# First sample's two adapter matmuls taken straight in fp32, with double-buffered raw W1/W2 staging, renumbered split counters and a reordered prologue and scalar-engine step

A Trainium2 kernel in raw Bass, reviewed for correctness before it was run.

## The reference

~~~python
import numpy as np
import jax
import jax.numpy as jnp
def _softmax(x, axis=-1):
    return jax.nn.softmax(x, axis=axis)
def _gelu(x):
    return jax.nn.gelu(x, approximate=True)
def _silu(x):
    return jax.nn.silu(x)
def _sigmoid(x):
    return jax.nn.sigmoid(x)
def _layernorm(x, axis=-1, eps=1e-05):
    m = jnp.mean(x, axis=axis, keepdims=True)
    v = jnp.var(x, axis=axis, keepdims=True)
    return (x - m) / jnp.sqrt(v + eps)
def _scatter_add(tgt, idx, src, axis=0):
    return tgt.at[idx].add(src)
def _segment_sum(src, seg, n):
    return jax.ops.segment_sum(src, seg, n)
kernel_name = 'mk_cond_resid_d2_seqx_r2_54c91c'
def setup_inputs(seed: int=0):
    np.random.seed(seed)
    _w = jnp.asarray
    def _rec_inputs():
        import jax
        import jax.numpy as jnp
        _rk = jax.random.key(seed)
        x = -7.109e-05 + 0.9999 * jax.random.normal(jax.random.fold_in(_rk, 1), (8, 1024, 512), jnp.float32)
        _lenS = 1024 - jax.random.randint(jax.random.fold_in(_rk, 7), (8,), 0, max(1, 1024 // 4) + 1, jnp.int32)
        _lenS2 = 1024 - jax.random.randint(jax.random.fold_in(_rk, 8), (8,), 0, max(1, 1024 // 4) + 1, jnp.int32)
        itok_B_0_8 = jax.random.randint(jax.random.fold_in(_rk, 11), (8,), 0, 9, jnp.int32)
        itok_B_0_63 = jax.random.randint(jax.random.fold_in(_rk, 12), (8,), 0, 64, jnp.int32)
        return (x, itok_B_0_8, itok_B_0_63)
    x, itok_B_0_8, itok_B_0_63 = _rec_inputs()
    def _L0_cond_setup():
        import jax, jax.numpy as jnp
        import numpy as np
        LN_EPS = 1e-05
        key = jax.random.key(seed)
        ks = jax.random.split(key, 8)
        B, S, H, A, L = (32, 1024, 512, 128, 10)
        return {'hidden_states': jax.random.normal(ks[0], (B, S, H), dtype=jnp.float32), 'language_ids': jax.random.randint(ks[1], (B,), 0, L, dtype=jnp.int64), 'W1': jax.random.normal(ks[2], (L, H, A), dtype=jnp.float32) * (1.0 / np.sqrt(H)), 'b1': jnp.zeros((L, A), dtype=jnp.float32), 'W2': jax.random.normal(ks[3], (L, A, H), dtype=jnp.float32) * (1.0 / np.sqrt(A)), 'b2': jnp.zeros((L, H), dtype=jnp.float32), 'gamma': jnp.ones((L, H), dtype=jnp.float32), 'beta': jnp.zeros((L, H), dtype=jnp.float32)}
    _L0_cond_all = _L0_cond_setup()
    _L0_cond_in = {k: v for k, v in _L0_cond_all.items() if k in ('W1', 'b1', 'W2', 'b2', 'gamma', 'beta')}
    del _L0_cond_all
    def _L1_cond_setup():
        import jax, jax.numpy as jnp
        import numpy as np
        NUM_CATEGORIES = 64
        INPUT_DIM = 512
        HIDDEN_DIM = 512
        B = 128
        S = 64
        key = jax.random.key(seed)
        kx, kc, kw = jax.random.split(key, 3)
        x = jax.random.normal(kx, (B, S, INPUT_DIM), dtype=jnp.float32)
        cat_ids = jax.random.randint(kc, (B,), 0, NUM_CATEGORIES, dtype=jnp.int32)
        W = 0.02 * jax.random.normal(kw, (NUM_CATEGORIES, INPUT_DIM, HIDDEN_DIM), dtype=jnp.float32)
        b = jnp.zeros((NUM_CATEGORIES, HIDDEN_DIM), dtype=jnp.float32)
        return {'x': x, 'cat_ids': cat_ids, 'W': W, 'b': b}
    _L1_cond_all = _L1_cond_setup()
    _L1_cond_in = {k: v for k, v in _L1_cond_all.items() if k in ('W', 'b')}
    del _L1_cond_all
    return {'x': x, 'itok_B_0_8': itok_B_0_8, 'itok_B_0_63': itok_B_0_63, 'L0_cond_W1': _L0_cond_in['W1'], 'L0_cond_b1': _L0_cond_in['b1'], 'L0_cond_W2': _L0_cond_in['W2'], 'L0_cond_b2': _L0_cond_in['b2'], 'L0_cond_gamma': _L0_cond_in['gamma'], 'L0_cond_beta': _L0_cond_in['beta'], 'L1_cond_W': _L1_cond_in['W'], 'L1_cond_b': _L1_cond_in['b']}
def reference(x, itok_B_0_8, itok_B_0_63, L0_cond_W1, L0_cond_b1, L0_cond_W2, L0_cond_b2, L0_cond_gamma, L0_cond_beta, L1_cond_W, L1_cond_b):
    import jax
    import jax.numpy as jnp
    def _L0_cond_ref(hidden_states, language_ids, W1, b1, W2, b2, gamma, beta):
        import jax, jax.numpy as jnp
        import numpy as np
        LN_EPS = 1e-05
        w1 = W1[language_ids]
        w2 = W2[language_ids]
        h = jnp.einsum('bsh,bha->bsa', hidden_states, w1) + b1[language_ids][:, None, :]
        h = jax.nn.relu(h)
        adapted = jnp.einsum('bsa,bah->bsh', h, w2) + b2[language_ids][:, None, :]
        x = hidden_states + adapted
        mean = jnp.mean(x, axis=-1, keepdims=True)
        var = jnp.mean(jnp.square(x - mean), axis=-1, keepdims=True)
        normed = (x - mean) * jax.lax.rsqrt(var + LN_EPS)
        return normed * gamma[language_ids][:, None, :] + beta[language_ids][:, None, :]
    def _L1_cond_ref(x, cat_ids, W, b):
        import jax, jax.numpy as jnp
        import numpy as np
        NUM_CATEGORIES = 64
        INPUT_DIM = 512
        HIDDEN_DIM = 512
        B = 128
        S = 64
        selected_W = W[cat_ids]
        selected_b = b[cat_ids]
        out = jnp.einsum('bsd,bdh->bsh', x, selected_W) + selected_b[:, None, :]
        return out
    x = x + _L0_cond_ref(x, itok_B_0_8, L0_cond_W1, L0_cond_b1, L0_cond_W2, L0_cond_b2, L0_cond_gamma, L0_cond_beta)
    x = x + _L1_cond_ref(x, itok_B_0_63, L1_cond_W, L1_cond_b)
    return x
_drawn_inputs = setup_inputs
def setup_inputs(seed=0):
    import zlib
    import numpy as np
    out = dict(_drawn_inputs(seed))
    spreads = {'L0_cond_b1': (0.0, 0.1),
     'L0_cond_b2': (0.0, 0.1),
     'L0_cond_gamma': (1.0, 0.2),
     'L0_cond_beta': (0.0, 0.1),
     'L1_cond_b': (0.0, 0.1)}
    factors = {}
    for name, (base, spread) in spreads.items():
        noise = np.random.default_rng([zlib.crc32(name.encode()), seed]).standard_normal(out[name].shape)
        drawn = base * np.exp(spread * noise) if base else spread * noise
        out[name] = jnp.asarray(drawn.astype(out[name].dtype))
    for name, factor in factors.items():
        out[name] = (out[name] * factor).astype(out[name].dtype)
    return out
~~~

## The kernel before

This version passed the check below.

~~~python
from contextlib import ExitStack
import concourse.bass as bass
from concourse import mybir
P = 128
def cond_resid_kernel(nc, x_rows, x_cols, l0_ids, l1_ids, w1_all, w2_all, b2_all, b1_cols,
                      ln_cols, w_all, b_cols, out_cols):
    f32, f32r, i32 = mybir.dt.float32, mybir.dt.float32r, mybir.dt.int32
    ALU = mybir.AluOpType
    ACT = mybir.ActivationFunctionType
    ds = bass.ds
    SAMPLES = l0_ids.shape[1]
    D = x_rows.shape[1]
    A = w1_all.shape[1]
    KC = D // P
    BLOCK = KC
    NB = BLOCK * P
    TILES = x_rows.shape[0] // P
    PER = TILES // SAMPLES
    BLOCKS = TILES // BLOCK
    assert A == P and NB == 512 and D == 512 and PER == 2 * BLOCK
    EPS = 1e-05
    LOAD_COLS, LOAD_ROWS = 10, 6
    XHI, XLO, UP = 7, 6, 5
    BIAS_ROWS = 3
    DOWN = 0
    NORM = -1
    TURN = -4
    MERGE = -5
    OUT = -9
    FINISH = -10
    FIRST, LAST = -XHI, TILES - 1 - FINISH
    DVE_H_SPLITS = 2
    WARM_UPS = 20
    def there(i):
        return 0 <= i < TILES
    with ExitStack() as ctx:
        def sb(name, shape, dt=f32):
            return ctx.enter_context(nc.sbuf_tensor(name, shape, dt))
        def ps(name):
            return ctx.enter_context(nc.psum_tensor(name, [P, 512], f32))
        def sem(name):
            return ctx.enter_context(nc.semaphore(name))
        XC, XR, WR, OS = 16, 8, 8, 4
        xT = sb("xT", [P, XC, NB])
        xrow = sb("xrow", [P, XR, D])
        xT_hi = sb("xT_hi", [P, KC, NB], f32r)
        xT_lo = sb("xT_lo", [P, KC, NB], f32r)
        hT = sb("hT", [P, 2, NB])
        hT_hi = sb("hT_hi", [P, 2, NB], f32r)
        hT_lo = sb("hT_lo", [P, 2, NB], f32r)
        y = sb("y", [P, WR, D])
        x1T_hi = sb("x1T_hi", [P, WR, NB], f32r)
        x1T_lo = sb("x1T_lo", [P, WR, NB], f32r)
        out_sb = sb("out_sb", [P, OS, NB])
        w1 = sb("w1", [P, KC, A])
        w2 = sb("w2", [P, D])
        w = sb("w", [P, KC, D])
        w1_hi = sb("w1_hi", [P, 2, KC, A], f32r)
        w1_lo = sb("w1_lo", [P, 2, KC, A], f32r)
        w2_hi = sb("w2_hi", [P, 2, D], f32r)
        w2_lo = sb("w2_lo", [P, 2, D], f32r)
        w_hi = sb("w_hi", [P, 2, KC, D], f32r)
        w_lo = sb("w_lo", [P, 2, KC, D], f32r)
        b2_rows = sb("b2_rows", [P, 2, D])
        b1 = sb("b1", [P, SAMPLES])
        gamma_beta = sb("gamma_beta", [P, SAMPLES, 2 * KC])
        b = sb("b", [P, SAMPLES, KC])
        ident = sb("ident", [P, P])
        ids0 = sb("ids0", [1, SAMPLES], i32)
        ids1 = sb("ids1", [1, SAMPLES], i32)
        eps = sb("eps", [P, 1])
        table = sb("table", [P, 1])
        stats = sb("stats", [P, WR, 6])
        mean_var = sb("mean_var", [P, WR, 2])
        std = sb("std", [P, WR])
        neg_half_var = sb("neg_half_var", [P, WR])
        rstd0 = sb("rstd0", [P, WR])
        newton = sb("newton", [P, WR])
        rstd = sb("rstd", [P, WR])
        shift = sb("shift", [P, WR])
        h_ps = [ps(f"h_ps{k}") for k in range(2)]
        down_ps = [ps(f"down_ps{k}") for k in range(2)]
        turn_ps = [ps(f"turn_ps{k}") for k in range(2)]
        out_ps = [ps(f"out_ps{k}") for k in range(2)]
        first_cols_in = [sem(f"first_cols_in{k}") for k in range(KC)]
        cols_in = [sem(f"cols_in{k}") for k in range(XC // 2)]
        rows_in = [sem(f"rows_in{k}") for k in range(XR // 2)]
        stored = [sem(f"stored{k}") for k in range(OS)]
        ids0_in, ids1_in = sem("ids0_in"), sem("ids1_in")
        w1_in, w2_in, w_in = sem("w1_in"), sem("w2_in"), sem("w_in")
        b2_in = [sem(f"b2_in{k}") for k in range(2)]
        b1_in = [sem(f"b1_in{m}") for m in range(SAMPLES)]
        gamma_beta_in = [sem(f"gamma_beta_in{m}") for m in range(SAMPLES)]
        b_in = [sem(f"b_in{m}") for m in range(SAMPLES)]
        up_done, down_done, turn_done, out_done = (sem(n) for n in ("up_done", "down_done", "turn_done", "out_done"))
        xhi_done, xlo_done = sem("xhi_done"), sem("xlo_done")
        relu_done, hhi_done, hlo_done = sem("relu_done"), sem("hhi_done"), sem("hlo_done")
        rowbias_done, y_done = sem("rowbias_done"), sem("y_done")
        stats_done, mean_var_done, std_done, rstd0_done, newton_done, rstd_done, shift_done, norm_done = (
            sem(n) for n in ("stats_done", "mean_var_done", "std_done", "rstd0_done", "newton_done", "rstd_done",
                             "shift_done", "norm_done"))
        merge_done, x1hi_done, x1lo_done, final_done = (
            sem(n) for n in ("merge_done", "x1hi_done", "x1lo_done", "final_done"))
        w1hi_done, w1lo_done, w2hi_done, w2lo_done, diag_done, whi_done, wlo_done = (
            sem(n) for n in ("w1hi_done", "w1lo_done", "w2hi_done", "w2lo_done", "diag_done", "whi_done", "wlo_done"))
        ident_zero, ident_done, eps_done = (sem(n) for n in ("ident_zero", "ident_done", "eps_done"))
        def wait_cols(engine, i):
            if i < KC:
                engine.wait_ge(first_cols_in[i], 16)
            else:
                pair, slots = i // 2, XC // 2
                before = 0 if pair % slots < KC // 2 else 1
                engine.wait_ge(cols_in[pair % slots], 16 * (pair // slots + before))
        block = ctx.enter_context(nc.Block())
        @block.sync
        def _(sp):
            row0 = {0: sp.value_load(l0_ids[0:1, 0:1], min_val=0, max_val=w1_all.shape[0] // D - 1)}
            row1 = {}
            def l0_row(m, rows):
                if m not in row0:
                    if m == 1:
                        sp.wait_ge(ids0_in, 16)
                    row0[m] = sp.value_load(ids0[0:1, m:m + 1], min_val=0, max_val=w1_all.shape[0] // D - 1)
                return sp.snap(row0[m] * rows)
            def l1_row(m, rows):
                if m not in row1:
                    if m == 0:
                        sp.wait_ge(ids1_in, 16)
                    row1[m] = sp.value_load(ids1[0:1, m:m + 1], min_val=0, max_val=w_all.shape[0] // D - 1)
                return sp.snap(row1[m] * rows)
            def load_w1(m):
                row = l0_row(m, D)
                if m >= 1:
                    sp.wait_ge(w1lo_done, m)
                sp.dma_start(w1[:], w1_all[ds(row, D), :].rearrange("(k p) a -> p k a", p=P)).then_inc(w1_in, 16)
            def load_w2(m):
                row = l0_row(m, A)
                if m >= 1:
                    sp.wait_ge(w2lo_done, m)
                sp.dma_start(w2[:], w2_all[ds(row, A), :]).then_inc(w2_in, 16)
            def load_w(m):
                row = l1_row(m, D)
                if m >= 1:
                    sp.wait_ge(wlo_done, KC * m)
                sp.dma_start(w[:], w_all[ds(row, D), :].rearrange("(k p) n -> p k n", p=P)).then_inc(w_in, 16)
            def load_b1(m):
                row = l0_row(m, P)
                sp.dma_start(b1[:, m:m + 1], b1_cols[ds(row, P), :]).then_inc(b1_in[m], 16)
            def load_b2(m):
                row = l0_row(m, 1)
                if m >= 2:
                    sp.wait_ge(rowbias_done, PER * (m - 1))
                sp.dma_start(b2_rows[:, m % 2, :], b2_all[ds(row, 1), :].to_broadcast([P, D])
                             ).then_inc(b2_in[m % 2], 16)
            def load_gamma_beta(m):
                row = l0_row(m, P)
                sp.dma_start(gamma_beta[:, m, :], ln_cols[ds(row, P), :]).then_inc(gamma_beta_in[m], 16)
            def load_b(m):
                row = l1_row(m, P)
                sp.dma_start(b[:, m, :], b_cols[ds(row, P), :]).then_inc(b_in[m], 16)
            def load_first_cols(k):
                sp.dma_start(xT[:, k, :], x_cols[k * P:(k + 1) * P, 0:NB]).then_inc(first_cols_in[k], 16)
            def load_cols(i):
                m, half, k = i // PER, (i // BLOCK) % 2, i % KC
                if i >= XC:
                    sp.wait_ge(merge_done, i + 2 - XC)
                sp.dma_start(xT[:, i % XC:i % XC + 2, :],
                             x_cols[m * D + k * P:m * D + (k + 2) * P, half * NB:(half + 1) * NB]
                             .rearrange("(c p) n -> p c n", p=P)).then_inc(cols_in[i // 2 % (XC // 2)], 16)
            def load_rows(i):
                if i >= XR:
                    sp.wait_ge(y_done, i + 2 - XR)
                sp.dma_start(xrow[:, i % XR:i % XR + 2, :],
                             x_rows[i * P:(i + 2) * P, :].rearrange("(t p) d -> p t d", p=P)
                             ).then_inc(rows_in[i // 2 % (XR // 2)], 16)
            def store(i):
                m, half, k = i // PER, (i // BLOCK) % 2, i % KC
                sp.wait_ge(final_done, i + 1)
                sp.dma_start(out_cols[m * D + k * P:m * D + (k + 1) * P, half * NB:(half + 1) * NB],
                             out_sb[:, i % OS, :]).then_inc(stored[i % OS], 16)
            load_w1(0)
            for k in range(1, KC):
                load_first_cols(k)
            load_cols(4)
            load_b1(0)
            load_w2(0)
            load_rows(0)
            load_b2(0)
            load_cols(6)
            load_rows(2)
            load_cols(8)
            load_w1(1)
            load_rows(4)
            load_w(0)
            load_gamma_beta(0)
            load_w2(1)
            load_b1(1)
            def step(s):
                if s >= 0 and s % 2 == 0 and there(s + LOAD_COLS):
                    load_cols(s + LOAD_COLS)
                if (s + 12) % PER == 0 and 2 <= (s + 12) // PER < SAMPLES:
                    load_w1((s + 12) // PER)
                if (s + 9) % PER == 0 and 1 <= (s + 9) // PER < SAMPLES:
                    load_w2((s + 9) // PER)
                    load_b1((s + 9) // PER)
                if (s + 8) % PER == 0 and 1 <= (s + 8) // PER < SAMPLES:
                    load_b2((s + 8) // PER)
                if (s + 3) % PER == 0 and 1 <= (s + 3) // PER < SAMPLES:
                    load_gamma_beta((s + 3) // PER)
                if s >= 0 and s % 2 == 0 and there(s + LOAD_ROWS):
                    load_rows(s + LOAD_ROWS)
                if (s + 1) % PER == 0 and 1 <= (s + 1) // PER < SAMPLES:
                    load_w((s + 1) // PER)
                if s % PER == 2 and there(s):
                    load_b(s // PER)
                if there(s + FINISH):
                    store(s + FINISH)
            for s in range(0, LAST + 1):
                step(s)
            for k in range(OS):
                sp.wait_ge(stored[k], 16 * (TILES // OS))
        @block.scalar
        def _(act):
            def x_hi(i):
                wait_cols(act, i)
                if i >= KC:
                    act.wait_ge(up_done, i - KC + 1)
                nc.scalar.copy(xT_hi[:, i % KC, :], xT[:, i % XC, :]).then_inc(xhi_done, 1)
            def w1_high(m):
                act.wait_ge(w1_in, 16 * (m + 1))
                if m >= 2:
                    act.wait_ge(up_done, PER * (m - 1))
                nc.scalar.copy(w1_hi[:, m % 2], w1[:]).then_inc(w1hi_done, 1)
            def w2_high(m):
                act.wait_ge(w2_in, 16 * (m + 1))
                if m >= 2:
                    act.wait_ge(down_done, PER * (m - 1))
                nc.scalar.copy(w2_hi[:, m % 2], w2[:]).then_inc(w2hi_done, 1)
            def w_high(m, k):
                act.wait_ge(diag_done, m + 1)
                if m >= 2:
                    act.wait_ge(out_done, PER * (m - 1))
                nc.scalar.copy(w_hi[:, m % 2, k], w[:, k]).then_inc(whi_done, 1)
            def relu(blk):
                m = blk // 2
                act.wait_ge(up_done, BLOCK * (blk + 1))
                if blk % 2 == 0:
                    act.wait_ge(b1_in[m], 16)
                if blk >= 2:
                    act.wait_ge(hlo_done, blk - 1)
                nc.scalar.activation(hT[:, blk % 2, :], h_ps[blk % 2][:], ACT.Relu, bias=b1[:, m:m + 1]
                                     ).then_inc(relu_done, 1)
            def h_high(blk):
                act.wait_ge(relu_done, blk + 1)
                if blk >= 2:
                    act.wait_ge(down_done, BLOCK * (blk - 1))
                nc.scalar.copy(hT_hi[:, blk % 2, :], hT[:, blk % 2, :]).then_inc(hhi_done, 1)
            def standard(i):
                r = i % WR
                act.wait_ge(mean_var_done, i + 1)
                nc.scalar.activation(std[:, r:r + 1], mean_var[:, r, 1:2], ACT.Sqrt, bias=eps[:]
                                     ).then_inc(std_done, 1)
            def normalise(i):
                r = slice(i % WR, i % WR + 1)
                act.wait_ge(shift_done, i + 1)
                nc.scalar.activation(y[:, i % WR, :], y[:, i % WR, :], ACT.Identity, bias=shift[:, r],
                                     scale=rstd[:, r]).then_inc(norm_done, 1)
            def x1_high(i):
                beta = KC + i % KC
                act.wait_ge(merge_done, i + 1)
                if i >= WR:
                    act.wait_ge(out_done, BLOCK * (i // BLOCK - 1))
                nc.scalar.activation(x1T_hi[:, i % WR, :], turn_ps[i % 2][:], ACT.Identity,
                                     bias=gamma_beta[:, i // PER, beta:beta + 1]).then_inc(x1hi_done, 1)
            def finish(i):
                act.wait_ge(out_done, i + 1)
                if i % PER == 0:
                    act.wait_ge(b_in[i // PER], 16)
                if i >= OS:
                    act.wait_ge(stored[i % OS], 16 * (i // OS))
                nc.scalar.activation(out_sb[:, i % OS, :], out_ps[i % 2][:], ACT.Identity,
                                     bias=b[:, i // PER, i % KC:i % KC + 1]).then_inc(final_done, 1)
            def step(s):
                if there(s + FINISH):
                    finish(s + FINISH)
                if there(s + MERGE):
                    x1_high(s + MERGE)
                if there(s + NORM):
                    normalise(s + NORM)
                if there(s + XHI):
                    x_hi(s + XHI)
                if (s + UP) % BLOCK == BLOCK - 1 and there(s + UP):
                    relu((s + UP) // BLOCK)
                m, part = s // PER, s % PER
                if part == 0 and 1 <= m + 1 < SAMPLES:
                    w1_high(m + 1)
                if part == 4 and 0 <= m + 1 < SAMPLES:
                    w2_high(m + 1)
                if 2 <= part < 2 + KC and 0 <= m < SAMPLES:
                    w_high(m, part - 2)
                if (s + UP) % BLOCK == BLOCK - 1 and there(s + UP):
                    h_high((s + UP) // BLOCK)
                if there(s + DOWN):
                    standard(s + DOWN)
            nc.scalar.dma_start(xT[:, 0, :], x_cols[0:P, 0:NB]).then_inc(first_cols_in[0], 16)
            nc.scalar.dma_start(ids0[:], l0_ids).then_inc(ids0_in, 16)
            nc.scalar.dma_start(ids1[:], l1_ids).then_inc(ids1_in, 16)
            act.wait_ge(eps_done, 1)
            nc.scalar.activation(table[:], eps[:], ACT.Sqrt)
            x_hi(0)
            w1_high(0)
            for s in range(FIRST + 1, LAST + 1):
                step(s)
        @block.vector
        def _(dve):
            nc.vector.memset(eps[:], EPS).then_inc(eps_done, 1)
            def x_lo(i):
                dve.wait_ge(xhi_done, i + 1)
                nc.vector.tensor_tensor(xT_lo[:, i % KC, :], xT[:, i % XC, :],
                                        xT_hi[:, i % KC, :].bitcast(f32), ALU.subtract).then_inc(xlo_done, 1)
            def h_low(blk):
                dve.wait_ge(hhi_done, blk + 1)
                nc.vector.tensor_tensor(hT_lo[:, blk % 2, :], hT[:, blk % 2, :],
                                        hT_hi[:, blk % 2, :].bitcast(f32), ALU.subtract).then_inc(hlo_done, 1)
            def add_rows(i):
                dve.wait_ge(down_done, i + 1)
                dve.wait_ge(rowbias_done, i + 1)
                if i >= WR:
                    dve.wait_ge(turn_done, BLOCK * (i // BLOCK - 1))
                nc.vector.tensor_tensor(y[:, i % WR, :], down_ps[i % 2][:], xrow[:, i % XR, :], ALU.add
                                        ).then_inc(y_done, 1)
            def statistics(i):
                dve.wait_ge(y_done, i + 1)
                nc.vector.bn_stats(stats[:, i % WR, :], y[:, i % WR, :]).then_inc(stats_done, 1)
            def mean_variance(i):
                dve.wait_ge(stats_done, i + 1)
                nc.vector.bn_aggr(mean_var[:, i % WR, :], stats[:, i % WR, :]).then_inc(mean_var_done, 1)
            def rstd_start(i):
                r = slice(i % WR, i % WR + 1)
                dve.wait_ge(std_done, i + 1)
                nc.vector.tensor_scalar(neg_half_var[:, r], mean_var[:, i % WR, 1:2], -0.5, -0.5 * EPS,
                                        ALU.mult, ALU.add)
                nc.vector.reciprocal(rstd0[:, r], std[:, r]).then_inc(rstd0_done, 1)
            def rstd_newton(i):
                r = slice(i % WR, i % WR + 1)
                dve.wait_ge(rstd0_done, i + 1)
                nc.vector.tensor_scalar(newton[:, r], neg_half_var[:, r], rstd0[:, r], rstd0[:, r],
                                        ALU.mult, ALU.mult).then_inc(newton_done, 1)
            def rstd_end(i):
                r = slice(i % WR, i % WR + 1)
                dve.wait_ge(newton_done, i + 1)
                nc.vector.tensor_scalar(rstd[:, r], newton[:, r], 1.5, rstd0[:, r], ALU.add, ALU.mult
                                        ).then_inc(rstd_done, 1)
            def mean_shift(i):
                r = slice(i % WR, i % WR + 1)
                dve.wait_ge(rstd_done, i + 1)
                nc.vector.tensor_scalar(shift[:, r], mean_var[:, i % WR, 0:1], rstd[:, r], -1.0,
                                        ALU.mult, ALU.mult).then_inc(shift_done, 1)
            def merge(i):
                gamma = i % KC
                dve.wait_ge(turn_done, i + 1)
                if i % PER == 0:
                    dve.wait_ge(gamma_beta_in[i // PER], 16)
                nc.vector.scalar_tensor_tensor(turn_ps[i % 2][:], turn_ps[i % 2][:],
                                               gamma_beta[:, i // PER, gamma:gamma + 1],
                                               xT[:, i % XC, :], ALU.mult, ALU.add).then_inc(merge_done, 1)
            def x1_low(i):
                beta = KC + i % KC
                dve.wait_ge(x1hi_done, i + 1)
                nc.vector.scalar_tensor_tensor(x1T_lo[:, i % WR, :], turn_ps[i % 2][:],
                                               gamma_beta[:, i // PER, beta:beta + 1],
                                               x1T_hi[:, i % WR, :].bitcast(f32),
                                               ALU.add, ALU.subtract).then_inc(x1lo_done, 1)
            def step(s):
                if there(s + MERGE):
                    merge(s + MERGE)
                elif there(s + XLO):
                    x_lo(s + XLO)
                if there(s + NORM):
                    rstd_start(s + NORM)
                if there(s + NORM):
                    rstd_newton(s + NORM)
                if there(s + DOWN):
                    add_rows(s + DOWN)
                if there(s + NORM):
                    rstd_end(s + NORM)
                if there(s + MERGE):
                    x1_low(s + MERGE)
                if there(s + NORM):
                    mean_shift(s + NORM)
                if there(s + DOWN):
                    statistics(s + DOWN)
                if there(s + MERGE) and there(s + XLO):
                    x_lo(s + XLO)
                if there(s + DOWN):
                    mean_variance(s + DOWN)
                if (s + UP) % BLOCK == BLOCK - 1 and 0 <= (s + UP) // BLOCK < DVE_H_SPLITS:
                    h_low((s + UP) // BLOCK)
            for s in range(-XLO, LAST + 1):
                step(s)
        @block.gpsimd
        def _(pool):
            nc.gpsimd.memset(ident[:], 0.0).then_inc(ident_zero, 1)
            pool.wait_ge(ident_zero, 1)
            nc.gpsimd.affine_select(out=ident[:], in_=ident[:], compare_op=ALU.not_equal, fill=1.0, base=0,
                                    pattern=[[-1, P]], channel_multiplier=1).then_inc(ident_done, 1)
            def bias_rows(i):
                m = i // PER
                pool.wait_ge(rows_in[i // 2 % (XR // 2)], 16 * (i // XR + 1))
                if i % PER == 0:
                    pool.wait_ge(b2_in[m % 2], 16 * (m // 2 + 1))
                nc.gpsimd.tensor_tensor(xrow[:, i % XR, :], xrow[:, i % XR, :], b2_rows[:, m % 2, :],
                                        ALU.add).then_inc(rowbias_done, 1)
            def h_low(blk):
                pool.wait_ge(hhi_done, blk + 1)
                nc.gpsimd.tensor_tensor(hT_lo[:, blk % 2, :], hT[:, blk % 2, :],
                                        hT_hi[:, blk % 2, :].bitcast(f32), ALU.subtract).then_inc(hlo_done, 1)
            def w1_low(m):
                pool.wait_ge(w1hi_done, m + 1)
                nc.gpsimd.tensor_tensor(w1_lo[:, m % 2], w1[:], w1_hi[:, m % 2].bitcast(f32),
                                        ALU.subtract).then_inc(w1lo_done, 1)
            def w2_low(m):
                pool.wait_ge(w2hi_done, m + 1)
                nc.gpsimd.tensor_tensor(w2_lo[:, m % 2], w2[:], w2_hi[:, m % 2].bitcast(f32),
                                        ALU.subtract).then_inc(w2lo_done, 1)
            def w_diagonal(m):
                pool.wait_ge(w_in, 16 * (m + 1))
                diagonal = w[:].rearrange("p k (j c) -> p (k j) c", c=P)[:, 0:KC * KC:KC + 1, :]
                nc.gpsimd.tensor_tensor(diagonal, diagonal, ident[:].unsqueeze(1).to_broadcast([P, KC, P]),
                                        ALU.add).then_inc(diag_done, 1)
            def w_low(m, k):
                pool.wait_ge(whi_done, KC * m + k + 1)
                nc.gpsimd.tensor_tensor(w_lo[:, m % 2, k], w[:, k], w_hi[:, m % 2, k].bitcast(f32),
                                        ALU.subtract).then_inc(wlo_done, 1)
            def step(s):
                if (s + UP) % BLOCK == BLOCK - 1 and DVE_H_SPLITS <= (s + UP) // BLOCK < BLOCKS:
                    h_low((s + UP) // BLOCK)
                if there(s + BIAS_ROWS):
                    bias_rows(s + BIAS_ROWS)
                m, part = s // PER, s % PER
                if part == 0 and 1 <= m + 1 < SAMPLES:
                    w1_low(m + 1)
                if part == 4 and 0 <= m + 1 < SAMPLES:
                    w2_low(m + 1)
                if part == 1 and 0 <= m < SAMPLES:
                    w_diagonal(m)
                if 2 <= part < 2 + KC and 0 <= m < SAMPLES:
                    w_low(m, part - 2)
            pool.wait_ge(ident_done, 1)
            w1_low(0)
            for s in range(FIRST + 1, TILES):
                step(s)
        @block.tensor
        def _(pe):
            def product(out, terms, first=True, last=True):
                for n, (lhsT, rhs) in enumerate(terms):
                    mm = nc.tensor.matmul(out, lhsT, rhs, start=first and n == 0,
                                          stop=last and n == len(terms) - 1)
                return mm
            def up(i):
                k, blk, m = i % KC, i // BLOCK, i // PER
                pe.wait_ge(xlo_done, i + 1)
                if i % PER == 0:
                    pe.wait_ge(w1lo_done, m + 1)
                if k == 0 and blk >= 2:
                    pe.wait_ge(relu_done, blk - 1)
                hi, lo = w1_hi[:, m % 2, k], w1_lo[:, m % 2, k]
                product(h_ps[blk % 2][:], [(hi, xT_hi[:, k]), (lo, xT_hi[:, k]), (hi, xT_lo[:, k])],
                        first=k == 0, last=k == KC - 1).then_inc(up_done, 1)
            def first_up():
                pe.wait_ge(w1hi_done, 1)
                for k in range(KC):
                    pe.wait_ge(xlo_done, k + 1)
                    product(h_ps[0][:], [(w1_hi[:, 0, k], xT_hi[:, k]), (w1_hi[:, 0, k], xT_lo[:, k])],
                            first=k == 0, last=False)
                pe.wait_ge(w1lo_done, 1)
                for k in range(KC):
                    product(h_ps[0][:], [(w1_lo[:, 0, k], xT_hi[:, k])], first=False, last=k == KC - 1
                            ).then_inc(up_done, 1)
            def down(i):
                blk, m = i // BLOCK, i // PER
                rows = slice((i % BLOCK) * P, (i % BLOCK + 1) * P)
                if i % BLOCK == 0:
                    pe.wait_ge(hlo_done, blk + 1)
                if i % PER == 0:
                    pe.wait_ge(w2lo_done, m + 1)
                if i >= 2:
                    pe.wait_ge(y_done, i - 1)
                hi, lo = hT_hi[:, blk % 2, rows], hT_lo[:, blk % 2, rows]
                product(down_ps[i % 2][:], [(hi, w2_hi[:, m % 2]), (hi, w2_lo[:, m % 2]), (lo, w2_hi[:, m % 2])]
                        ).then_inc(down_done, 1)
            def turn(i):
                k, blk = i % KC, i // BLOCK
                if k == 0:
                    pe.wait_ge(norm_done, BLOCK * (blk + 1))
                if i >= 2:
                    pe.wait_ge(x1lo_done, i - 1)
                for t in range(BLOCK):
                    mm = nc.tensor.transpose(turn_ps[i % 2][:, t * P:(t + 1) * P],
                                             y[:, (blk * BLOCK + t) % WR, k * P:(k + 1) * P], ident[:])
                mm.then_inc(turn_done, 1)
            def out(i):
                j, blk, m = i % KC, i // BLOCK, i // PER
                if i % PER == 0:
                    pe.wait_ge(wlo_done, KC * (m + 1))
                if j == 0:
                    pe.wait_ge(x1lo_done, BLOCK * (blk + 1))
                if i >= 2:
                    pe.wait_ge(final_done, i - 1)
                cols = slice(j * P, (j + 1) * P)
                terms = []
                for k in range(KC):
                    hi, lo = w_hi[:, m % 2, k, cols], w_lo[:, m % 2, k, cols]
                    x1 = (blk * BLOCK + k) % WR
                    terms += [(hi, x1T_hi[:, x1]), (lo, x1T_hi[:, x1]), (hi, x1T_lo[:, x1])]
                product(out_ps[i % 2][:], terms).then_inc(out_done, 1)
            def step(s):
                if there(s + DOWN):
                    down(s + DOWN)
                if there(s + UP):
                    up(s + UP)
                if there(s + OUT):
                    out(s + OUT)
                if there(s + TURN):
                    turn(s + TURN)
            pe.wait_ge(ident_done, 1)
            for _ in range(WARM_UPS):
                nc.tensor.matmul(turn_ps[0][:, :P], ident[:], ident[:], start=True, stop=True)
            first_up()
            for s in range(BLOCK - UP, TILES - OUT):
                step(s)
def kernel(x, itok_B_0_8, itok_B_0_63, L0_cond_W1, L0_cond_b1, L0_cond_W2, L0_cond_b2, L0_cond_gamma,
           L0_cond_beta, L1_cond_W, L1_cond_b):
    import numpy as np
    import concourse.bacc as bacc
    from concourse.bass_utils import run_bass_kernel_spmd
    x, W1, W2, W = (np.asarray(a) for a in (x, L0_cond_W1, L0_cond_W2, L1_cond_W))
    S, R, D = x.shape
    def columns(a):
        a = np.asarray(a)
        return a.reshape(a.shape[0], -1, P).transpose(0, 2, 1).reshape(a.shape[0] * P, -1)
    arrays = {
        "x_rows": x.reshape(S * R, D),
        "x_cols": x.transpose(0, 2, 1).reshape(S * D, R),
        "l0_ids": np.asarray(itok_B_0_8).reshape(1, S),
        "l1_ids": np.asarray(itok_B_0_63).reshape(1, S),
        "w1_all": W1.reshape(-1, W1.shape[-1]),
        "w2_all": W2.reshape(-1, D),
        "b2_all": np.asarray(L0_cond_b2),
        "b1_cols": columns(L0_cond_b1),
        "ln_cols": np.concatenate([columns(L0_cond_gamma), columns(L0_cond_beta)], axis=1),
        "w_all": W.reshape(-1, D),
        "b_cols": columns(L1_cond_b),
    }
    arrays = {n: np.ascontiguousarray(a) for n, a in arrays.items()}
    nc = bacc.Bacc("TRN2", target_bir_lowering=False, num_devices=1)
    args = [nc.dram_tensor(n, a.shape, mybir.dt.from_np(a.dtype), kind="ExternalInput").ap()
            for n, a in arrays.items()]
    out = nc.dram_tensor("out_cols", (S * D, R), mybir.dt.float32, kind="ExternalOutput").ap()
    cond_resid_kernel(nc, *args, out)
    r = run_bass_kernel_spmd(nc, [arrays], core_ids=[0])
    got = r.results[0]["out_cols"]
    return np.ascontiguousarray(got.reshape(S, D, R).transpose(0, 2, 1))
~~~

## The change

The pipeline used to wait at its start for high/low splits of the first weights, columns and hidden activations. This version feeds sample 0's up and down products to the tensor engine as plain fp32 operands, so those splits begin only with sample 1 and their counters start there. Raw W1 and W2 get two slots each, so sample 1's weights can be fetched while sample 0 still reads its own. Initial loads are spread over the two hardware DMA issuers, and the scalar engine's step is reordered to serve the critical chain first.

~~~diff
--- before.py
+++ after.py
@@ -28,9 +28,8 @@
     MERGE = -5
     OUT = -9
     FINISH = -10
     FIRST, LAST = -XHI, TILES - 1 - FINISH
-    DVE_H_SPLITS = 2
     WARM_UPS = 20
     def there(i):
         return 0 <= i < TILES
     with ExitStack() as ctx:
@@ -51,10 +50,10 @@
         y = sb("y", [P, WR, D])
         x1T_hi = sb("x1T_hi", [P, WR, NB], f32r)
         x1T_lo = sb("x1T_lo", [P, WR, NB], f32r)
         out_sb = sb("out_sb", [P, OS, NB])
-        w1 = sb("w1", [P, KC, A])
-        w2 = sb("w2", [P, D])
+        w1 = sb("w1", [P, 2, KC, A])
+        w2 = sb("w2", [P, 2, D])
         w = sb("w", [P, KC, D])
         w1_hi = sb("w1_hi", [P, 2, KC, A], f32r)
         w1_lo = sb("w1_lo", [P, 2, KC, A], f32r)
         w2_hi = sb("w2_hi", [P, 2, D], f32r)
@@ -129,16 +128,20 @@
                     row1[m] = sp.value_load(ids1[0:1, m:m + 1], min_val=0, max_val=w_all.shape[0] // D - 1)
                 return sp.snap(row1[m] * rows)
             def load_w1(m):
                 row = l0_row(m, D)
-                if m >= 1:
-                    sp.wait_ge(w1lo_done, m)
-                sp.dma_start(w1[:], w1_all[ds(row, D), :].rearrange("(k p) a -> p k a", p=P)).then_inc(w1_in, 16)
+                if m == 2:
+                    sp.wait_ge(up_done, PER)
+                if m >= 3:
+                    sp.wait_ge(w1lo_done, m - 2)
+                sp.dma_start(w1[:, m % 2], w1_all[ds(row, D), :].rearrange("(k p) a -> p k a", p=P)).then_inc(w1_in, 16)
             def load_w2(m):
                 row = l0_row(m, A)
-                if m >= 1:
-                    sp.wait_ge(w2lo_done, m)
-                sp.dma_start(w2[:], w2_all[ds(row, A), :]).then_inc(w2_in, 16)
+                if m == 2:
+                    sp.wait_ge(down_done, PER)
+                if m >= 3:
+                    sp.wait_ge(w2lo_done, m - 2)
+                sp.dma_start(w2[:, m % 2], w2_all[ds(row, A), :]).then_inc(w2_in, 16)
             def load_w(m):
                 row = l1_row(m, D)
                 if m >= 1:
                     sp.wait_ge(wlo_done, KC * m)
@@ -178,22 +181,21 @@
                 sp.wait_ge(final_done, i + 1)
                 sp.dma_start(out_cols[m * D + k * P:m * D + (k + 1) * P, half * NB:(half + 1) * NB],
                              out_sb[:, i % OS, :]).then_inc(stored[i % OS], 16)
             load_w1(0)
-            for k in range(1, KC):
-                load_first_cols(k)
+            load_first_cols(3)
             load_cols(4)
+            load_w2(0)
             load_b1(0)
-            load_w2(0)
             load_rows(0)
             load_b2(0)
             load_cols(6)
+            load_w1(1)
             load_rows(2)
             load_cols(8)
-            load_w1(1)
-            load_rows(4)
             load_w(0)
             load_gamma_beta(0)
+            load_rows(4)
             load_w2(1)
             load_b1(1)
             def step(s):
                 if s >= 0 and s % 2 == 0 and there(s + LOAD_COLS):
@@ -222,21 +224,21 @@
         @block.scalar
         def _(act):
             def x_hi(i):
                 wait_cols(act, i)
-                if i >= KC:
+                if i >= PER + KC:
                     act.wait_ge(up_done, i - KC + 1)
                 nc.scalar.copy(xT_hi[:, i % KC, :], xT[:, i % XC, :]).then_inc(xhi_done, 1)
             def w1_high(m):
                 act.wait_ge(w1_in, 16 * (m + 1))
-                if m >= 2:
+                if m >= 3:
                     act.wait_ge(up_done, PER * (m - 1))
-                nc.scalar.copy(w1_hi[:, m % 2], w1[:]).then_inc(w1hi_done, 1)
+                nc.scalar.copy(w1_hi[:, m % 2], w1[:, m % 2]).then_inc(w1hi_done, 1)
             def w2_high(m):
                 act.wait_ge(w2_in, 16 * (m + 1))
-                if m >= 2:
+                if m >= 3:
                     act.wait_ge(down_done, PER * (m - 1))
-                nc.scalar.copy(w2_hi[:, m % 2], w2[:]).then_inc(w2hi_done, 1)
+                nc.scalar.copy(w2_hi[:, m % 2], w2[:, m % 2]).then_inc(w2hi_done, 1)
             def w_high(m, k):
                 act.wait_ge(diag_done, m + 1)
                 if m >= 2:
                     act.wait_ge(out_done, PER * (m - 1))
@@ -245,15 +247,17 @@
                 m = blk // 2
                 act.wait_ge(up_done, BLOCK * (blk + 1))
                 if blk % 2 == 0:
                     act.wait_ge(b1_in[m], 16)
-                if blk >= 2:
-                    act.wait_ge(hlo_done, blk - 1)
+                if 2 <= blk < 4:
+                    act.wait_ge(down_done, BLOCK * (blk - 1))
+                if blk >= 4:
+                    act.wait_ge(hlo_done, blk - 3)
                 nc.scalar.activation(hT[:, blk % 2, :], h_ps[blk % 2][:], ACT.Relu, bias=b1[:, m:m + 1]
                                      ).then_inc(relu_done, 1)
             def h_high(blk):
                 act.wait_ge(relu_done, blk + 1)
-                if blk >= 2:
+                if blk >= 4:
                     act.wait_ge(down_done, BLOCK * (blk - 1))
                 nc.scalar.copy(hT_hi[:, blk % 2, :], hT[:, blk % 2, :]).then_inc(hhi_done, 1)
             def standard(i):
                 r = i % WR
@@ -280,49 +284,44 @@
                     act.wait_ge(stored[i % OS], 16 * (i // OS))
                 nc.scalar.activation(out_sb[:, i % OS, :], out_ps[i % 2][:], ACT.Identity,
                                      bias=b[:, i // PER, i % KC:i % KC + 1]).then_inc(final_done, 1)
             def step(s):
+                if there(s + MERGE):
+                    x1_high(s + MERGE)
+                if (s + UP) % BLOCK == BLOCK - 1 and there(s + UP):
+                    relu((s + UP) // BLOCK)
+                if PER <= s + XHI < TILES:
+                    x_hi(s + XHI)
+                if (s + UP) % BLOCK == BLOCK - 1 and PER <= s + UP < TILES:
+                    h_high((s + UP) // BLOCK)
+                if there(s + NORM):
+                    normalise(s + NORM)
                 if there(s + FINISH):
                     finish(s + FINISH)
-                if there(s + MERGE):
-                    x1_high(s + MERGE)
-                if there(s + NORM):
-                    normalise(s + NORM)
-                if there(s + XHI):
-                    x_hi(s + XHI)
-                if (s + UP) % BLOCK == BLOCK - 1 and there(s + UP):
-                    relu((s + UP) // BLOCK)
                 m, part = s // PER, s % PER
                 if part == 0 and 1 <= m + 1 < SAMPLES:
                     w1_high(m + 1)
-                if part == 4 and 0 <= m + 1 < SAMPLES:
+                if part == 4 and 1 <= m + 1 < SAMPLES:
                     w2_high(m + 1)
                 if 2 <= part < 2 + KC and 0 <= m < SAMPLES:
                     w_high(m, part - 2)
-                if (s + UP) % BLOCK == BLOCK - 1 and there(s + UP):
-                    h_high((s + UP) // BLOCK)
                 if there(s + DOWN):
                     standard(s + DOWN)
-            nc.scalar.dma_start(xT[:, 0, :], x_cols[0:P, 0:NB]).then_inc(first_cols_in[0], 16)
+            for k in range(KC - 1):
+                nc.scalar.dma_start(xT[:, k, :], x_cols[k * P:(k + 1) * P, 0:NB]).then_inc(first_cols_in[k], 16)
             nc.scalar.dma_start(ids0[:], l0_ids).then_inc(ids0_in, 16)
             nc.scalar.dma_start(ids1[:], l1_ids).then_inc(ids1_in, 16)
             act.wait_ge(eps_done, 1)
             nc.scalar.activation(table[:], eps[:], ACT.Sqrt)
-            x_hi(0)
-            w1_high(0)
             for s in range(FIRST + 1, LAST + 1):
                 step(s)
         @block.vector
         def _(dve):
             nc.vector.memset(eps[:], EPS).then_inc(eps_done, 1)
             def x_lo(i):
-                dve.wait_ge(xhi_done, i + 1)
+                dve.wait_ge(xhi_done, i - PER + 1)
                 nc.vector.tensor_tensor(xT_lo[:, i % KC, :], xT[:, i % XC, :],
                                         xT_hi[:, i % KC, :].bitcast(f32), ALU.subtract).then_inc(xlo_done, 1)
-            def h_low(blk):
-                dve.wait_ge(hhi_done, blk + 1)
-                nc.vector.tensor_tensor(hT_lo[:, blk % 2, :], hT[:, blk % 2, :],
-                                        hT_hi[:, blk % 2, :].bitcast(f32), ALU.subtract).then_inc(hlo_done, 1)
             def add_rows(i):
                 dve.wait_ge(down_done, i + 1)
                 dve.wait_ge(rowbias_done, i + 1)
                 if i >= WR:
@@ -373,9 +372,9 @@
                                                ALU.add, ALU.subtract).then_inc(x1lo_done, 1)
             def step(s):
                 if there(s + MERGE):
                     merge(s + MERGE)
-                elif there(s + XLO):
+                elif PER <= s + XLO < TILES:
                     x_lo(s + XLO)
                 if there(s + NORM):
                     rstd_start(s + NORM)
                 if there(s + NORM):
@@ -389,14 +388,12 @@
                 if there(s + NORM):
                     mean_shift(s + NORM)
                 if there(s + DOWN):
                     statistics(s + DOWN)
-                if there(s + MERGE) and there(s + XLO):
+                if there(s + MERGE) and PER <= s + XLO < TILES:
                     x_lo(s + XLO)
                 if there(s + DOWN):
                     mean_variance(s + DOWN)
-                if (s + UP) % BLOCK == BLOCK - 1 and 0 <= (s + UP) // BLOCK < DVE_H_SPLITS:
-                    h_low((s + UP) // BLOCK)
             for s in range(-XLO, LAST + 1):
                 step(s)
         @block.gpsimd
         def _(pool):
@@ -411,18 +408,18 @@
                     pool.wait_ge(b2_in[m % 2], 16 * (m // 2 + 1))
                 nc.gpsimd.tensor_tensor(xrow[:, i % XR, :], xrow[:, i % XR, :], b2_rows[:, m % 2, :],
                                         ALU.add).then_inc(rowbias_done, 1)
             def h_low(blk):
-                pool.wait_ge(hhi_done, blk + 1)
+                pool.wait_ge(hhi_done, blk - 1)
                 nc.gpsimd.tensor_tensor(hT_lo[:, blk % 2, :], hT[:, blk % 2, :],
                                         hT_hi[:, blk % 2, :].bitcast(f32), ALU.subtract).then_inc(hlo_done, 1)
             def w1_low(m):
-                pool.wait_ge(w1hi_done, m + 1)
-                nc.gpsimd.tensor_tensor(w1_lo[:, m % 2], w1[:], w1_hi[:, m % 2].bitcast(f32),
+                pool.wait_ge(w1hi_done, m)
+                nc.gpsimd.tensor_tensor(w1_lo[:, m % 2], w1[:, m % 2], w1_hi[:, m % 2].bitcast(f32),
                                         ALU.subtract).then_inc(w1lo_done, 1)
             def w2_low(m):
-                pool.wait_ge(w2hi_done, m + 1)
-                nc.gpsimd.tensor_tensor(w2_lo[:, m % 2], w2[:], w2_hi[:, m % 2].bitcast(f32),
+                pool.wait_ge(w2hi_done, m)
+                nc.gpsimd.tensor_tensor(w2_lo[:, m % 2], w2[:, m % 2], w2_hi[:, m % 2].bitcast(f32),
                                         ALU.subtract).then_inc(w2lo_done, 1)
             def w_diagonal(m):
                 pool.wait_ge(w_in, 16 * (m + 1))
                 diagonal = w[:].rearrange("p k (j c) -> p (k j) c", c=P)[:, 0:KC * KC:KC + 1, :]
@@ -432,23 +429,22 @@
                 pool.wait_ge(whi_done, KC * m + k + 1)
                 nc.gpsimd.tensor_tensor(w_lo[:, m % 2, k], w[:, k], w_hi[:, m % 2, k].bitcast(f32),
                                         ALU.subtract).then_inc(wlo_done, 1)
             def step(s):
-                if (s + UP) % BLOCK == BLOCK - 1 and DVE_H_SPLITS <= (s + UP) // BLOCK < BLOCKS:
-                    h_low((s + UP) // BLOCK)
                 if there(s + BIAS_ROWS):
                     bias_rows(s + BIAS_ROWS)
+                if (s + UP) % BLOCK == BLOCK - 1 and PER <= s + UP < TILES:
+                    h_low((s + UP) // BLOCK)
                 m, part = s // PER, s % PER
                 if part == 0 and 1 <= m + 1 < SAMPLES:
                     w1_low(m + 1)
-                if part == 4 and 0 <= m + 1 < SAMPLES:
+                if part == 4 and 1 <= m + 1 < SAMPLES:
                     w2_low(m + 1)
                 if part == 1 and 0 <= m < SAMPLES:
                     w_diagonal(m)
                 if 2 <= part < 2 + KC and 0 <= m < SAMPLES:
                     w_low(m, part - 2)
             pool.wait_ge(ident_done, 1)
-            w1_low(0)
             for s in range(FIRST + 1, TILES):
                 step(s)
         @block.tensor
         def _(pe):
@@ -458,38 +454,45 @@
                                           stop=last and n == len(terms) - 1)
                 return mm
             def up(i):
                 k, blk, m = i % KC, i // BLOCK, i // PER
-                pe.wait_ge(xlo_done, i + 1)
-                if i % PER == 0:
-                    pe.wait_ge(w1lo_done, m + 1)
+                if i < PER:
+                    wait_cols(pe, i)
+                    if i == 0:
+                        pe.wait_ge(w1_in, 16)
+                else:
+                    pe.wait_ge(xlo_done, i - PER + 1)
+                    if i % PER == 0:
+                        pe.wait_ge(w1lo_done, m)
                 if k == 0 and blk >= 2:
                     pe.wait_ge(relu_done, blk - 1)
-                hi, lo = w1_hi[:, m % 2, k], w1_lo[:, m % 2, k]
-                product(h_ps[blk % 2][:], [(hi, xT_hi[:, k]), (lo, xT_hi[:, k]), (hi, xT_lo[:, k])],
-                        first=k == 0, last=k == KC - 1).then_inc(up_done, 1)
-            def first_up():
-                pe.wait_ge(w1hi_done, 1)
-                for k in range(KC):
-                    pe.wait_ge(xlo_done, k + 1)
-                    product(h_ps[0][:], [(w1_hi[:, 0, k], xT_hi[:, k]), (w1_hi[:, 0, k], xT_lo[:, k])],
-                            first=k == 0, last=False)
-                pe.wait_ge(w1lo_done, 1)
-                for k in range(KC):
-                    product(h_ps[0][:], [(w1_lo[:, 0, k], xT_hi[:, k])], first=False, last=k == KC - 1
-                            ).then_inc(up_done, 1)
+                if i < PER:
+                    terms = [(w1[:, 0, k], xT[:, i % XC, :])]
+                else:
+                    hi, lo = w1_hi[:, m % 2, k], w1_lo[:, m % 2, k]
+                    terms = [(hi, xT_hi[:, k]), (lo, xT_hi[:, k]), (hi, xT_lo[:, k])]
+                product(h_ps[blk % 2][:], terms, first=k == 0, last=k == KC - 1).then_inc(up_done, 1)
             def down(i):
                 blk, m = i // BLOCK, i // PER
                 rows = slice((i % BLOCK) * P, (i % BLOCK + 1) * P)
-                if i % BLOCK == 0:
-                    pe.wait_ge(hlo_done, blk + 1)
-                if i % PER == 0:
-                    pe.wait_ge(w2lo_done, m + 1)
+                if i < PER:
+                    if i % BLOCK == 0:
+                        pe.wait_ge(relu_done, blk + 1)
+                    if i == 0:
+                        pe.wait_ge(w2_in, 16)
+                else:
+                    if i % BLOCK == 0:
+                        pe.wait_ge(hlo_done, blk - 1)
+                    if i % PER == 0:
+                        pe.wait_ge(w2lo_done, m)
                 if i >= 2:
                     pe.wait_ge(y_done, i - 1)
-                hi, lo = hT_hi[:, blk % 2, rows], hT_lo[:, blk % 2, rows]
-                product(down_ps[i % 2][:], [(hi, w2_hi[:, m % 2]), (hi, w2_lo[:, m % 2]), (lo, w2_hi[:, m % 2])]
-                        ).then_inc(down_done, 1)
+                if i < PER:
+                    terms = [(hT[:, blk % 2, rows], w2[:, 0, :])]
+                else:
+                    hi, lo = hT_hi[:, blk % 2, rows], hT_lo[:, blk % 2, rows]
+                    terms = [(hi, w2_hi[:, m % 2]), (hi, w2_lo[:, m % 2]), (lo, w2_hi[:, m % 2])]
+                product(down_ps[i % 2][:], terms).then_inc(down_done, 1)
             def turn(i):
                 k, blk = i % KC, i // BLOCK
                 if k == 0:
                     pe.wait_ge(norm_done, BLOCK * (blk + 1))
@@ -525,9 +528,10 @@
                     turn(s + TURN)
             pe.wait_ge(ident_done, 1)
             for _ in range(WARM_UPS):
                 nc.tensor.matmul(turn_ps[0][:, :P], ident[:], ident[:], start=True, stop=True)
-            first_up()
+            for i in range(BLOCK):
+                up(i)
             for s in range(BLOCK - UP, TILES - OUT):
                 step(s)
 def kernel(x, itok_B_0_8, itok_B_0_63, L0_cond_W1, L0_cond_b1, L0_cond_W2, L0_cond_b2, L0_cond_gamma,
            L0_cond_beta, L1_cond_W, L1_cond_b):
~~~

## The check

The check is the build for the chip, then a run in the instruction-level simulator with its race detector on. The run must end, and the outputs must be finite and agree with the reference within bounds. The ways it can end:

A. it passes
B. a data race: two accesses to the same memory (SBUF, PSUM or DRAM) that nothing orders, a PSUM bank conflict among them
C. a semaphore race: a wait that different increments can meet, or an increment or clear that is not ordered with a wait and can change what the wait sees
D. deadlock or hang: instructions wait on each other for ever, whether the build finds the cycle, the simulator stops, or the run times out
E. NaN or inf turns up in an output or on the way
F. wrong values: finite, but they differ from the reference by more than the check allows
G. a read of memory that was never written or still holds another tile's data, or an access out of bounds
H. the build refuses the kernel: no space, an operand or instruction that the hardware rules do not allow, or a check of the builder such as low-precision accumulation
I. the chip stops the program with an error

## The review, before the run

Geometry: 8 samples, 64 tiles, PER 8, BLOCK 4, 16 blocks.

**Raw weight slots (data).** PE reads `w1[:, 0, k]` for tiles 0–7. `load_w1(2)` refills slot 0 after `sp.wait_ge(up_done, PER)`, which is correct. For m >= 3, `w1lo_done >= m - 2` names `w1_low(m-2)`, the last reader of that slot. `w2` is the same with `down_done`.

**Weight semaphores.** `w1_in` and `w2_in` each remain a single semaphore.
- Previously `load_w1(1)` sat behind `w1lo_done >= 1`. That implied `w1_in >= 16` had been observed, so only one load was ever in flight per semaphore.
- Now m = 0 and m = 1 both issue from the SP prologue with no wait on the first completion. The only wait before `load_w1(1)` is `ids0_in`, and `ids1_in` also lies before `load_w2(1)`. Neither concerns a weight load.
- PE waits `pe.wait_ge(w1_in, 16)` in `up(0)` and `pe.wait_ge(w2_in, 16)` in `down(0)`. With two +16 increments outstanding, either load, or a mixture of partial engine completions, can bring the count to 16.
- The Trainium skill's page "DMA: Bandwidth & Descriptors" says completion is not FIFO per issuing engine, and asks for one semaphore per in-flight slot.
- Every other load stream keeps this rule, for example `first_cols_in[k]`, `cols_in[pair]`, `rows_in[pair]`, `b1_in[m]`, and `b2_in[m % 2]` with a wait before reuse.
- The waits for 32 are sound. `load_w1(2)` follows `load_rows(8)`, which needs `y_done >= 2`. That needs `rstd_start(0)`, hence `standard(0)`, which ACT runs after `w1_high(1)`. `load_w2(2)` needs `down_done >= 8`, hence `y_done >= 6`, hence `standard(4)`, which follows `w2_high(1)`.

**hT.** `relu(2)` and `relu(3)` wait `down_done` 4 and 8, PE's last direct reads. From block 4, `hlo_done >= blk - 3` is exactly `h_low(blk-2)`. `h_high` from block 4 waits `down_done >= 4*(blk-1)`; blocks 2 and 3 are first uses. Safe.

**xT_hi/xT_lo.** Tiles 8–11 are first uses; from 12, `up_done >= i - 3` covers `up(i-4)`. `xhi_done` and `xlo_done` at `i - PER + 1` match counters starting at tile 8. Each `x_lo` for 8..63 is issued once across the `elif` and the later `if`.

**xT.** PE now reads raw columns after `wait_cols(pe, i)`. `load_cols(16)` waits `merge_done >= 2`, which lies behind `turn_done`, later on PE than those ups. All four first loads are issued: 0–2 on ACT, 3 on SP.

**Split weights.** `w1_high(2)` and `w2_high(2)` use slot 0, which sample 0 no longer fills. From m = 3 the waits are `PER*(m-1)`. The low parts and PE use m, consistent with no split for sample 0.

**Deadlock.** At `turn(s-4)`, PE needs `normalise(s-1)` on ACT in step s. That needs `mean_shift(s-1)`, behind `x1_high(s-5)` and `add_rows(s)`. `down(s)` precedes the turn and `x1_high` precedes `normalise`, so there is no cycle. At `relu` in step s, `up(s+5)` needs `x_lo(s+5)` from DVE step s-1. `load_w1(2)` and `load_w2(2)` at SP steps 4 and 7 wait for work whose loads have already been issued.

**PSUM.** `h_ps` reuse waits on `relu_done`, `down_ps` on `y_done`. Each group starts with `start` at its first term.

**Build.** `w1` and `w2` add 4 KiB per partition, reaching about 201 KiB, below the roughly 208 KiB usable. Plain fp32 matmuls already existed in the warm-ups. Slices have the right shapes.

**Numerics.** Unsplit fp32 should be at least as accurate.

The place deserving least trust is `w1_in`/`w2_in`: in the prologue the wait for 16 no longer identifies the first load. A simulator that happens to finish the loads in order would give right values, but a detector that does not assume queue order should reject the wait.

Chances: A 15%, B 5%, C 75%, D 2%, E 0.5%, F 1%, G 0.5%, H 1%, I 0%.
Forecast: C.

## The result

The version failed with a semaphore race.

~~~text
SemaphoreRace: PE (I-3577) waits for semaphore $122 w1_in >= 16, which can be met by SP (I-69) (incremented it to 16) and also by SP (I-103) (incremented it to 32): on hardware the wait may pass after either.
~~~

## The repair

A later version passed the same check. Against the failing version:

~~~diff
--- before.py
+++ after.py
@@ -86,7 +86,9 @@
         rows_in = [sem(f"rows_in{k}") for k in range(XR // 2)]
         stored = [sem(f"stored{k}") for k in range(OS)]
         ids0_in, ids1_in = sem("ids0_in"), sem("ids1_in")
-        w1_in, w2_in, w_in = sem("w1_in"), sem("w2_in"), sem("w_in")
+        w_in = sem("w_in")
+        w1_in = [sem(f"w1_in{k}") for k in range(2)]
+        w2_in = [sem(f"w2_in{k}") for k in range(2)]
         b2_in = [sem(f"b2_in{k}") for k in range(2)]
         b1_in = [sem(f"b1_in{m}") for m in range(SAMPLES)]
         gamma_beta_in = [sem(f"gamma_beta_in{m}") for m in range(SAMPLES)]
@@ -133,14 +135,14 @@
                     sp.wait_ge(up_done, PER)
                 if m >= 3:
                     sp.wait_ge(w1lo_done, m - 2)
-                sp.dma_start(w1[:, m % 2], w1_all[ds(row, D), :].rearrange("(k p) a -> p k a", p=P)).then_inc(w1_in, 16)
+                sp.dma_start(w1[:, m % 2], w1_all[ds(row, D), :].rearrange("(k p) a -> p k a", p=P)).then_inc(w1_in[m % 2], 16)
             def load_w2(m):
                 row = l0_row(m, A)
                 if m == 2:
                     sp.wait_ge(down_done, PER)
                 if m >= 3:
                     sp.wait_ge(w2lo_done, m - 2)
-                sp.dma_start(w2[:, m % 2], w2_all[ds(row, A), :]).then_inc(w2_in, 16)
+                sp.dma_start(w2[:, m % 2], w2_all[ds(row, A), :]).then_inc(w2_in[m % 2], 16)
             def load_w(m):
                 row = l1_row(m, D)
                 if m >= 1:
@@ -229,12 +231,12 @@
                     act.wait_ge(up_done, i - KC + 1)
                 nc.scalar.copy(xT_hi[:, i % KC, :], xT[:, i % XC, :]).then_inc(xhi_done, 1)
             def w1_high(m):
-                act.wait_ge(w1_in, 16 * (m + 1))
+                act.wait_ge(w1_in[m % 2], 16 * (m // 2 + 1))
                 if m >= 3:
                     act.wait_ge(up_done, PER * (m - 1))
                 nc.scalar.copy(w1_hi[:, m % 2], w1[:, m % 2]).then_inc(w1hi_done, 1)
             def w2_high(m):
-                act.wait_ge(w2_in, 16 * (m + 1))
+                act.wait_ge(w2_in[m % 2], 16 * (m // 2 + 1))
                 if m >= 3:
                     act.wait_ge(down_done, PER * (m - 1))
                 nc.scalar.copy(w2_hi[:, m % 2], w2[:, m % 2]).then_inc(w2hi_done, 1)
@@ -458,7 +460,7 @@
                 if i < PER:
                     wait_cols(pe, i)
                     if i == 0:
-                        pe.wait_ge(w1_in, 16)
+                        pe.wait_ge(w1_in[0], 16)
                 else:
                     pe.wait_ge(xlo_done, i - PER + 1)
                     if i % PER == 0:
@@ -478,7 +480,7 @@
                     if i % BLOCK == 0:
                         pe.wait_ge(relu_done, blk + 1)
                     if i == 0:
-                        pe.wait_ge(w2_in, 16)
+                        pe.wait_ge(w2_in[0], 16)
                 else:
                     if i % BLOCK == 0:
                         pe.wait_ge(hlo_done, blk - 1)
~~~

## Why

**The fault.** The raw weights got two slots, `w1 = sb("w1", [P, 2, KC, A])`, but their loads kept one semaphore: `.then_inc(w1_in, 16)` for every m. The old guard `if m >= 1: sp.wait_ge(w1lo_done, m)` became `if m == 2` and `if m >= 3`, so `load_w1(1)` now waits for no use of the first load.

**The order of events.** In the prologue SP issues `load_w1(0)`, seven other loads, then `load_w1(1)`. The only semaphore wait between them is `ids0_in`, inside `l0_row`, and it concerns the ids DMA. Both weight loads can therefore be in flight together.

PE waits with `pe.wait_ge(w1_in, 16)` in `up(0)`. That is the only PE wait on `w1_in`, and the only wait on it for 16, so it is the one the tool names. Each load adds 16. In the tool's numbering, I-69 takes the count to 16 and I-103 to 32, so they are the first and second loads. Nothing makes the second wait until PE has passed its wait, and nothing orders the two completions. The count of 16 can come from part of each load, and then `w1[:, 0, k]` need not have landed.

The version before was safe with one semaphore. `load_w1(1)` waited for `w1lo_done >= 1`, which follows `w1_low(0)`, then `w1_high(0)`, then its wait for 16. Freeing the second slot removed this chain.

`w2_in` has the same shape: `load_w2(1)` lost its wait and `down(0)` waits for 16. The message shown names only `w1_in`. Whether `w2_in` would be reported next was not run.

**The repair.** It gives each slot its own semaphore, `w1_in[m % 2]` and `w2_in[m % 2]`, and restates each wait as the count for that slot. PE waits for `w1_in[0]` to reach 16, and ACT waits for `16 * (m // 2 + 1)`.

- On `w1_in[0]` the next load is m = 2. It stands behind `sp.wait_ge(up_done, PER)`, eight ups, the first of which contains PE's wait. So only `load_w1(0)` can bring the count to 16.
- The load after that, m = 4, waits for `w1lo_done >= 2`. This follows `w1_low(2)`, then `w1_high(2)` and its wait for 32.
- On `w1_in[1]`, `load_w1(3)` waits for `w1lo_done >= 1`, which follows `w1_high(1)` and its wait for 16.
- The W2 semaphores have the same chains through `down_done` and `w2lo_done`.

This is a cure, because the wait now identifies the load whose bytes are read. It also keeps the early prefetch that the second slot was meant to allow. The slot guards on `up_done`, `down_done`, `w1lo_done` and `w2lo_done` are unchanged, and they keep one load in flight per semaphore.

No line of the repair is unrelated. Moving `w_in` to its own line only splits the declaration. The W1 lines answer the message. The W2 lines remove the same pattern, and no run separates the two groups.

Restoring a wait before `load_w1(1)` and `load_w2(1)`, for example for `up_done >= 1` and `down_done >= 1`, should also order them, but it would delay the prefetch (not run).

## On a chip

Yes, it could do harm: the Trainium skill's page "DMA: Bandwidth & Descriptors" says that two DMAs in flight on one semaphore can let a wait pass before the first has fully landed, and reports stale data from this on trn2 in another program. Here the first products could then read W1 rows that have not arrived, with no error raised. About 2.25 MiB of other loads are issued between the two W1 loads, so one DMA engine would have to lag far behind another; no chip run of this kernel shows whether that happens.

## The review in hindsight

The review was right. The deciding step was to set the removed guard beside the unchanged semaphore: `load_w1(1)` used to sit "behind `w1lo_done >= 1`", and now "both issue from the SP prologue with no wait on the first completion". It then checked the waits that did remain, `ids0_in` and `ids1_in`, and saw that neither concerns a weight load.

The slot accounting for the data came out safe, and the review did not let that stand in for the semaphore accounting.

One gap is small. "The waits for 32 are sound" covers only m = 1, while the later ACT waits on the shared semaphores were not counted. For `w1_high(2)` a chain does hold. `load_w1(3)`, at SP step 12, follows `load_rows(16)`, which needs `y_done >= 10`. That needs `rstd_start(8)`, hence `standard(8)`, which ACT runs after `w1_high(2)`.

## What to carry to other kernels

When a buffer goes from one slot to two, split its DMA completion semaphore as well, and restate each wait as the count for its own slot. A guard that kept the buffer from being overwritten may also have been all that kept one load in flight per semaphore. For each wait on a load's semaphore, name the next increment of that semaphore and the line that holds it back until the wait has passed or the counted loads are known to have landed. A correct total count is not enough while a second load can supply it.
